# A change to a kernel

A Trainium2 kernel in raw Bass. Each change is traced through the code before it is run; then its result is given, and at the end why.

## The inputs

From the reference program:

~~~python
kernel_name = 'mk_cond_resid_d4_seqx_r8_055f47'
~~~

The reference program's inputs, by name, type and shape:

~~~text
x: float32 [8, 128, 512]
itok_B_2_6: int32 [8]
itok_B_1_7: int32 [8]
itok_B_0_23: int32 [8]
itok_Bx16_0_63: int32 [8, 16]
itok_B_207_1644: int32 [8]
L0_cond_W_gate: float32 [1376, 512]
L0_cond_W_up: float32 [1376, 512]
L0_cond_W_down: float32 [512, 1376]
L0_cond_A_gate: float32 [1, 16, 16, 512]
L0_cond_B_gate: float32 [1, 16, 1376, 16]
L0_cond_A_up: float32 [1, 16, 16, 512]
L0_cond_B_up: float32 [1, 16, 1376, 16]
L0_cond_A_down: float32 [1, 16, 16, 1376]
L0_cond_B_down: float32 [1, 16, 512, 16]
L1_cond_weight: float32 [512, 512]
L1_cond_bias: float32 [512]
L1_cond_lora_a_weights: float32 [8, 16, 512]
L1_cond_lora_b_weights: float32 [8, 512, 16]
L1_cond_scaling_factors: float32 [8]
L2_cond_W: float32 [512, 512]
L2_cond_b: float32 [512]
L2_cond_lora_As: float32 [32, 512, 16]
L2_cond_lora_Bs: float32 [32, 16, 512]
L3_cond_Wq: float32 [4096, 512]
L3_cond_Wk: float32 [1024, 512]
L3_cond_Wv: float32 [1024, 512]
L3_cond_Wo: float32 [512, 4096]
L3_cond_q_norm_w: float32 [128]
L3_cond_k_norm_w: float32 [128]
L3_cond_k_cache: float32 [64, 32, 8, 128]
L3_cond_v_cache: float32 [64, 32, 8, 128]
~~~

## The kernel

This version passes the check below. Parts that the changes do not touch are left out, as marked.

~~~python
from collections import namedtuple
from contextlib import ExitStack
import numpy as np
import concourse.bass as bass
from concourse import mybir
F32 = mybir.dt.float32
F32R = mybir.dt.float32r
I32 = mybir.dt.int32
F16 = mybir.dt.float16
ALU = mybir.AluOpType
ACT = mybir.ActivationFunctionType
AX = mybir.AxisListType
P = 128
B, S, H = 8, 128, 512
KT = H // P
R = 16
F = 1376
FT = -(-F // P)
FP = FT * P
B_TILES = ((0, 3), (3, 7), (7, 11))
BLK = 4
NT = B * S
TB = BLK * S
D, HQ, HK = 128, 32, 8
REP = HQ // HK
PAGES, PSIZE, NPP = 64, 32, 16
L = NPP * PSIZE
LT = L // P
NK = L + S
JT = NK // P
G = 2
NPAIR = HK // G
HP = G * REP
# ... lines 34 to 39 left out
FIRST = 1
# ... lines 41 to 45 left out
HALF = REP // 2
LIFT = 15.0 * float(np.log(2.0))
class Count:
    def __init__(self, sem, base=0):
        self.sem, self.base, self.n = sem, base, 0
# ... lines 51 to 53 left out
    def value(self, back=0):
        return self.base + (self.n - back)
def build_program(nc, a):
# ... lines 57 to 60 left out
    ctx = ExitStack()
    with ctx:
        def sem(name):
            return ctx.enter_context(nc.semaphore(name))
        def tensor(scope, name, shape, dt=F32):
            return scope.enter_context(nc.sbuf_tensor(name, shape, dt))
        bank = [ctx.enter_context(nc.psum_tensor(f"bank{i}", [P, 512], F32)) for i in range(2)]
        wide = [ctx.enter_context(nc.psum_tensor(f"wide{i}", [P, 1024], F32)) for i in range(2)]
        tail = [ctx.enter_context(nc.psum_tensor(f"tail{i}", [P, 512], F32)) for i in range(2)]
# ... lines 70 to 73 left out
        bits = tensor(ctx, "bits", [P, 4])
# ... lines 75 to 77 left out
        masks = tensor(ctx, "masks", [P, 4, BLK])
        adapters = tensor(ctx, "adapters", [P, 3, B], I32)
        seqlens = tensor(ctx, "seqlens", [P, B], I32)
        table = tensor(ctx, "table", [P, B, NPP], I32)
        pair_step = tensor(ctx, "pair_step", [P, 3, B // 2])
# ... lines 83 to 90 stand in the diff
        pos = tensor(ctx, "pos", [P, B])
        bias1 = tensor(ctx, "bias1", [P, KT])
        bias2 = tensor(ctx, "bias2", [P, KT])
        ss, var, rs, nt = (tensor(ctx, n, [P, NH]) for n in ("ss", "var", "rs", "nt"))
        mx, nm, den = (tensor(ctx, n, [P, HP]) for n in ("mx", "nm", "den"))
        rden, rden_rows = (tensor(ctx, n, [P, BLOCK]) for n in ("rden", "rden_rows"))
        q_scale = tensor(ctx, "q_scale", [P, 2, NH])
        tick = tensor(ctx, "tick", [P, 4])
        seq_f = tensor(ctx, "seq_f", [P, B])
        w012 = ExitStack()
# ... lines 101 to 106 stand in the diff
        s_small = sem("adapters_loaded")
        s_cache = sem("lengths_and_table_loaded")
# ... lines 109 to 115 left out
        wT = tensor(w012, "wT", [P, 2, 2, 2, KT, P], F32R)
        NB = [4 * (e - f) * 2 * P for f, e in B_TILES]
        with ExitStack() as gathered:
            b_raw = [tensor(gathered, f"b_raw{i}", [P, 4, n // 4]) for i, n in enumerate(NB)]
        with ExitStack() as split:
# ... lines 121 to 127 stand in the diff
        with ExitStack() as tokens:
            x_tok = tensor(tokens, "x_tokens", [P, B, H])
        tensor(w012, "big_space", [P, sum(NB)])
        t_hl = tensor(w012, "t_hl", [P, 2, NT], F32R)
        tm = tensor(w012, "tm", [P, 2, TB])
# ... lines 133 to 141 left out
        with ExitStack() as first:
            a_raw = tensor(first, "a_raw", [P, B, 2 * KT * R])
# ... lines 144 to 149 stand in the diff
        def flat(t, names):
# ... lines 151 to 160 stand in the diff
        s_trig = sem("angles_ready")
        s_sincos = sem("sines_ready")
# ... lines 163 to 178 left out
        s_braw = [sem(f"gate_up_b_gathered{i}") for i in range(len(B_TILES))]
# ... lines 180 to 196 left out
        s_actlo = sem("act_low_part_ready")
        s_d = sem("down_tile_used")
        s_rraw = [sem(f"{n}_rows_gathered") for n in ("down_b", "b1", "b2")]
        s_rhi = sem("b_rows_high_part_ready")
        s_rlo = sem("b_rows_low_part_ready")
# ... lines 202 to 209 left out
        s_thih = sem("a_rows_high_part_ready")
        s_tloh = sem("a_rows_low_part_ready")
        s_grp = sem("layer_out_full")
        s_x1 = sem("x_updated")
        s_xh = sem("x_updated_high_part")
        s_xl = sem("x_updated_low_part")
        s_xs = [sem(f"x_stored{c}") for c in range(2)]
        s_xlast = sem("last_samples_x_stored")
        s_tok = sem("x_tokens_ready")
        m_full = [sem(f"tokens_transposed{i}") for i in range(2)]
        m_free = [sem(f"tokens_copied{i}") for i in range(2)]
# ... lines 221 to 227 left out
        def quarter(stage, h):
            if stage == 5 and h >= 2:
                return tail[h - 2][:, :]
            return QUARTERS[(stage * KT + h) % len(QUARTERS)]
# ... lines 232 to 248 left out
        with nc.Block() as block:
            @block.sync
            def _(sp):
                pages_of, load_keys, load_rope, load_values, load_weights, turn_probs, run_attention = attention.sync(sp)
# ... lines 253 to 266 left out
                own = adapter_of(0, R)
# ... lines 268 to 287 left out
                own = adapter_of(1, 8)
# ... lines 289 to 294 left out
                own = adapter_of(2, 32)
# ... lines 296 to 321 left out
                sp.wait_ge(s_xl, 5 * KT)
# ... lines 323 to 329 left out
                sp.wait_ge(s_xl, 6 * KT)
                for i in range(B - 2, B):
# ... lines 332 to 343 stand in the diff
            def _(pool):
                prepare, low_weights, number_keys, split_keys, clear_bias, run_attention = attention.gpsimd(pool)
# ... lines 346 to 350 left out
                def gather(dst, index, src, done):
                    nc.gpsimd.indirect_dma_start(
                        dst, None, src, bass.IndirectOffsetOnAxis(ap=index, axis=0)).then_inc(done, 16)
                pool.wait_ge(s_rows, 1)
                pool.wait_ge(s_x[2 * KT - 1], 16)
# ... lines 356 to 362 stand in the diff
                for i, name in enumerate(("b_down", "b1", "b2")):
                    if i == 0:
# ... lines 365 to 372 stand in the diff
                pool.wait_ge(s_trig, 1)
                low_weights(0, 2, 4)
                pool.wait_ge(s_mask, 5)
                low_weights(0, 4, 6)
# ... lines 377 to 381 left out
                pool.wait_ge(s_xl, 5 * KT)
# ... lines 383 to 392 left out
            def _(pe):
# ... lines 394 to 466 left out
                def down_main(c, j, quarters=range(KT)):
# ... lines 468 to 470 left out
                    pe.wait_ge(s_actlo, n + 1)
                    for h in quarters:
                        if c and j == 0 and h >= 2:
                            pe.wait_ge(s_x1, h - 1)
                        for w_part, x_part in PASSES:
                            last = nc.tensor.matmul(quarter(c, h), wd_hl(j)[:, w_part, h * P:(h + 1) * P], act_hl[:, n % 2, x_part, :],
                                                    start=(j == 0 and w_part + x_part == 0), stop=False)
# ... lines 478 to 489 stand in the diff
                        if j < FT - 2:
                            down_main(c, j)
# ... lines 492 to 494 left out
                        elif j == FT - 2:
                            pe.wait_ge(s_actlo, c * FT + j + 1)
                            down_a_rows(c, j)
                            down_main(c, j, (0, 1))
                            pe.wait_ge(s_actlo, c * FT + j + 2)
# ... lines 500 to 515 left out
                def layer_quarter(stage, h, w, begun=False):
# ... lines 517 to 520 left out
                    for k in range(KT):
                        for w_part, x_part in PASSES:
                            last = nc.tensor.matmul(quarter(stage, h), w[:, w_part, k, h * P:(h + 1) * P], x_half(x_part, k, c),
                                                    start=(not begun and k == 0 and w_part + x_part == 0),
                                                    stop=(begun and k == KT - 1 and (w_part, x_part) == PASSES[-1]))
# ... lines 526 to 533 stand in the diff
                def fourth_quarter():
                    layer_quarter(5, 3, w2_hl, True).then_inc(s_grp, 1)
                for layer, (a_part, w_part_of, b_part) in enumerate(((a1_hl, w1_hl, b1_hl), (a2_hl, w2_hl, b2_hl))):
                    pe.wait_ge(s_a12lo, 2 * layer + 2)
                    for c in range(2):
                        stage = 2 * layer + 2 + c
                        pe.wait_ge(s_xl, (stage - 1) * KT)
# ... lines 541 to 556 left out
            def _(act_e):
                ac = nc.scalar
# ... lines 559 to 574 left out
                def high_b(n):
# ... lines 576 to 584 left out
                    ac.copy(b_hl[i][0:6 * R, q, :], b_raw[i][0:6 * R, q, :]).then_inc(s_bhi, 1)
                def high_silu(j):
                    for c in range(2):
# ... lines 588 to 590 left out
                        ac.activation(silu[:, c, :], gate_up_place(j, c, 0), ACT.Silu).then_inc(s_si, 1)
                def high_t():
                    for c in range(2):
                        for w in range(2):
# ... lines 595 to 603 stand in the diff
                        act_e.wait_ge(s_main, FT - 1)
                    else:
                        act_e.wait_ge(s_gu, 14 if j < 9 else 2 * FT)
                    ac.copy(wd_hl(j)[:, 0, :], w_raw[:, wd_slot(j), :]).then_inc(s_wdhi, 1)
                def high_act(n):
# ... lines 609 to 612 left out
                    else:
                        act_e.wait_ge(s_blo, len(B_STEPS))
# ... lines 615 to 620 stand in the diff
                        ac.copy(dst[:, c, :, 0:BLK * R].rearrange("p k (s r) -> p k s r", s=BLK),
                                a12_raw[i][:, c * BLK:(c + 1) * BLK].rearrange("p s k r -> p k s r")).then_inc(s_a12hi, 1)
                def high_w12(i, dst):
                    act_e.wait_ge(s_w12[i], 16)
                    act_e.wait_ge(s_d, 2 * FT if i else FT + 6)
                    ac.copy(dst[:, 0], w_raw[:, :, :]).then_inc(s_w12hi, 1)
                def high_tail(stage):
# ... lines 628 to 635 stand in the diff
                        act_e.wait_ge(s_x1, stage * KT + h + 1)
                        if h == 0:
                            act_e.wait_ge(s_grp, (stage + 1) * KT)
                        ac.copy(x_half(0, h, c), in_samples(xT[:, h, half(c)])).then_inc(s_xh, 1)
                act_e.wait_ge(s_wr[0], 16)
                ac.copy(wT[:, 0, 0, 0, :, :], w_gu[:, 0, 0]).then_inc(s_whi0, 1)
                high_x(0)
                act_e.wait_ge(s_wup, 16)
                ac.copy(wT[:, 0, 1, 0, :, :], w_gu[:, 0, 1]).then_inc(s_whi0, 1)
# ... lines 645 to 723 left out
            def _(dve):
                step = Count(s_dve)
                v = nc.vector
                def then(ins):
                    step.inc(ins)
                    dve.wait_ge(s_dve, step.value())
# ... lines 730 to 753 left out
                def low_t(c, w):
                    dve.wait_ge(s_thi, 2 * c + w + 1)
                    v.tensor_tensor(t_hl[2 * R:2 * 2 * R, w, half(c)], tm[2 * R:2 * 2 * R, w, :], t_hl[2 * R:2 * 2 * R, w, half(c)],
                                    ALU.subtract).then_inc(s_tlo, 1)
                def gated(j):
                    for c in range(2):
                        dve.wait_ge(s_si, 2 * j + c + 1)
                        v.tensor_tensor(act[:, j, half(c)], silu[:, c, :], gate_up_place(j, c, 1), ALU.mult).then_inc(s_act, 1)
                def low_down(j):
                    dve.wait_ge(s_wdhi, j + 1)
                    v.tensor_tensor(wd_hl(j)[:, 1, :], w_raw[:, wd_slot(j), :], wd_hl(j)[:, 0, :], ALU.subtract).then_inc(s_wdlo, 1)
                def low_act(n):
                    c, j = divmod(n, FT)
# ... lines 767 to 774 stand in the diff
                        parts = [dst[:, c, :, p * BLK * R:(p + 1) * BLK * R].rearrange("p k (s r) -> p k s r", s=BLK) for p in range(2)]
                        v.tensor_tensor(parts[1], a12_raw[i][:, c * BLK:(c + 1) * BLK].rearrange("p s k r -> p k s r"), parts[0],
                                        ALU.subtract).then_inc(s_a12lo, 1)
                def low_w12(i, dst):
                    dve.wait_ge(s_w12hi, i + 1)
                    v.tensor_tensor(dst[:, 1], w_raw[:, :, :], dst[:, 0], ALU.subtract).then_inc(s_w12lo, 1)
                def mask_tail(stage):
# ... lines 782 to 784 left out
                    if stage >= 2:
                        dve.wait_ge(s_tloh, stage - 1)
                    v.tensor_tensor(in_samples(tm[:, c, :]), in_samples(tail[c][:, :]),
                                    mask.rearrange("p (s o) -> p s o", o=1).to_broadcast([P, BLK, S]), ALU.mult).then_inc(s_mask, 1)
# ... lines 789 to 795 stand in the diff
                        dve.wait_ge(s_grp, stage * KT + h + 1)
                        if bias is None:
                            ins = v.tensor_tensor(xT[:, h, half(c)], quarter(stage, h), xT[:, h, half(c)], ALU.add)
                        else:
                            ins = v.scalar_tensor_tensor(xT[:, h, half(c)], quarter(stage, h), bias[:, h:h + 1], xT[:, h, half(c)], ALU.add, ALU.add)
# ... lines 801 to 806 left out
                def adapter_rows():
# ... lines 808 to 811 left out
                    v.tensor_scalar(bits[:, 0:1], lane_part[:, 1:2], 1.0 / R, None, ALU.mult)
                    v.tensor_scalar(bits[:, 1:2], lane_part[:, 2:3], 1.0 / (2 * R), None, ALU.mult)
                    v.tensor_copy(bits[:, 2:3], lane_part[:, 0:1])
                    dve.wait_ge(s_small, 16 * 3)
# ... lines 816 to 826 stand in the diff
                        v.tensor_copy(bit_hot[:, i, 1:2], bits[:, i:i + 1])
                        last = v.tensor_scalar(bit_hot[:, i, 0:1], bits[:, i:i + 1], -1.0, 1.0, ALU.mult, ALU.add)
                    then(last)
# ... lines 830 to 840 left out
                angle, turned = trig_out[:, 0, :, :], trig_out[:, 1, :, :]
# ... lines 842 to 979 left out
def build_attention(nc, a, tensor, sem, bank, wide, tail, ident, seq_f, table, prime, ss, var, rs, nt, mx, nm, den, rden, rden_rows, q_scale,
                    tick, xT, xh, x_tok, rope_all, token_place, s_x1, s_xl, s_ropemade, s_ropest, s_xs, s_xlast, s_init, m_full, m_free, s_grp,
                    x_scratch, rope_scratch, share_scratch, out):
    def place(offset, name, shape, dt=F32):
        with ExitStack() as at:
            if offset:
                tensor(at, f"before_{name}", [P, offset // 4])
            return tensor(at, name, shape, dt)
    wkvT = place(0, "wkvT", [P, 2, KT, 2 * G * D], F32R)
    wqT = [place(o, f"wq{i}T", [P, 2, KT, REP * D], F32R) for i, o in enumerate((16384, 94208))]
    w_ring = [place(32768 + i * 2048 if i < 6 else 151552 + (i - 6) * 2048, f"w_ring{i}", [P, H]) for i in range(NRING)]
    prT = [place(o, f"prT{i}", [P, REP, JT, S], F32R) for i, o in enumerate((45056, 77824))]
    vt = [place(o, f"vt{i}", [P, JT, G * D], F32R) for i, o in enumerate((55296, 88064))]
    woT = [place(o, f"woT{i}", [P, HP, H], F32R) for i, o in enumerate((61440, 118784))]
# ... lines 994 to 1000 stand in the diff
    k_raw = place(155648, "k_raw", [P, NPP, G, PSIZE])
    xTb = place(159744, "xTb", [P, 2, KT, S], F32R)
    bias = place(168960, "bias", [P, NK])
    kT = place(172032, "kT", [P, G, NK], F32R)
    kT_low = place(177152, "kT_low", [P, G, NK], F32R)
    qk = place(182272, "qk", [P, G, D])
# ... lines 1007 to 1013 left out
    v_raw = place(200704, "v_raw", [P, JT, G * D])
# ... lines 1015 to 1026 left out
    s_wl = [sem(f"weight_chunk_loaded{i}") for i in range(NRING)]
    s_whi = sem("weight_chunk_high_part_ready")
# ... lines 1029 to 1034 stand in the diff
    s_kc = sem("new_keys_copied")
    s_q0 = sem("first_queries_multiplied")
    s_q1 = sem("second_queries_begun")
    s_rope = sem("rotated")
# ... lines 1039 to 1053 left out
    s_laststored = sem("last_out_stored")
    s_ohi = sem("values_high_part_copied")
# ... lines 1056 to 1062 stand in the diff
    s_seen = sem("probs_seen_by_sync")
    c_full = [sem(f"chunk_full{i}") for i in range(2)]
# ... lines 1065 to 1067 left out
    NSTEP = 16
# ... lines 1069 to 1112 left out
    def gpsimd(pool):
# ... lines 1114 to 1143 left out
        def low_weights(pair, first, end):
            for i in range(first, end):
                pool.wait_ge(s_whi, chunks_done(pair, i + 1))
                nc.gpsimd.tensor_tensor(weight_place(i, 1), w_ring[i % NRING][:, :], weight_place(i, 0), ALU.subtract).then_inc(s_wlo, 1)
# ... lines 1148 to 1155 left out
        def split_values(u, n, high_too):
            if high_too:
                pool.wait_ge(s_vnew, u + 1)
                pool.wait_ge(s_v, u * (16 * NPP) + 16 * NPP)
                pool.wait_ge(s_pv, u * G + FIRST)
                carry(n)
                nc.gpsimd.tensor_copy(vt[0][:, :, :], v_raw[:, :, :]).then_inc(s_vhi, 1)
                pool.wait_ge(s_vhi, u + 1)
            else:
                pool.wait_ge(s_vhi, u + 1)
                carry(n)
            nc.gpsimd.tensor_tensor(vt[1][:, :, :], v_raw[:, :, :], vt[0][:, :, :], ALU.subtract).then_inc(s_vs, 1)
        def halve(u, n, k, first_turn, rest_too):
# ... lines 1169 to 1179 stand in the diff
                pool.wait_ge(s_th[0], u + 1)
                pool.wait_ge(s_tl, u * 2 + 1)
            carry(n)
            nc.gpsimd.tensor_copy(prT[1][:, k * HALF:(k + 1) * HALF].rearrange("p h j q -> p (h j) q"), turned[k][1]).then_inc(s_tl, 1)
        def turn(pair, b, n, share, then_x, extra=None, rest_low=None, left=()):
            u = unit(pair, b)
            own = chunk_pair(pair, extra)
            first_turn = extra and share is None
# ... lines 1188 to 1210 left out
            if first_turn:
                pool.wait_ge(s_grp, 6 * KT)
                clear_bias()
            share_room(u, share is not None)
            if first_turn:
                rest_low(2)
# ... lines 1217 to 1230 stand in the diff
                    low_weights(own, 6, 8)
                elif extra == "out":
                    low_weights(own, 4 * KT, 4 * KT + 1)
                halve(u, n + 1, 0, False, not extra)
                if extra == "next":
                    low_weights(own, 2 * KT, 2 * KT + 2)
                elif extra == "out":
                    low_weights(own, 4 * KT + 1, 4 * KT + 3)
                halve(u, n + 2, 1, False, not extra and then_x is not None)
                if extra == "next":
                    low_weights(own, 2 * KT + 2, 3 * KT)
# ... lines 1242 to 1251 stand in the diff
            turn(0, 0, 1, None, 1, "out", rest_low)
            turn(0, 1, 7, None, 2, left=LEFT)
# ... lines 1254 to 1268 left out
    def sync(sp):
# ... lines 1270 to 1282 left out
        def load_values(pair, b, pages):
            sp.wait_ge(s_vs, unit(pair, b) + FIRST)
# ... lines 1285 to 1288 left out
        def load_weights(pair, first, end):
            for i in range(first, end):
                if not isinstance(pair, int) or i >= NRING:
# ... lines 1292 to 1310 stand in the diff
            load_rope(pair, b)
            turn_probs(unit(pair, b) - 1)
# ... lines 1313 to 1342 left out
    def tensor_engine(pe, rest):
        def turn(pair, b, before, front, back, share, extra, projected, ahead):
            n, u, w = unit(pair, b), unit(pair, b - 1), unit(pair, b - 2)
            full = [Count(c, before[i]) for i, c in enumerate(c_full)]
            def begin(i):
                pe.wait_ge(c_free[i], full[i].value() + FIRST)
            first_turn = isinstance(b, int) and b == 0
# ... lines 1350 to 1457 left out
            if back:
                for k in range(2):
                    pe.wait_ge(s_th[k], u + 1)
                pe.wait_ge(s_vs, u + 1 + FIRST)
                pe.wait_ge(s_o, u * G + FIRST)
                highs = sums(0, range(JT), (0, 1), 0)
                if front:
                    sums(0, (0, 1), (0,), 1)
                    probs_wide(1, 0)
                else:
                    highs.then_inc(s_ph, 1)
                    sums(0, range(JT), (0,), 1).then_inc(s_pv, 1)
            if front:
                if not back:
                    rest.fourth_quarter()
                pe.wait_ge(s_rope, n * G + 2 + FIRST)
# ... lines 1474 to 1510 left out
    def scalar(act):
        ac = nc.scalar
# ... lines 1513 to 1515 left out
        def turn(pair, b, before, front, back, share, extra, projected, ahead, rest):
# ... lines 1517 to 1521 left out
            def squares(i, h0, m, first=None):
                for h in range(m):
                    head = bank[i][:, h * D:(h + 1) * D]
                    if m == G:
                        to = head
                    else:
                        to = (wide[0][:, i * H:(i + 1) * H] if back else first_squares[:, i, :])[:, h * D:(h + 1) * D]
                    last = ac.activation(to, head, ACT.Square, accum_out=ss[:, h0 + h:h0 + h + 1])
                    if h == 0 and first:
                        last.then_inc(first, 1)
                last.then_inc(c_free[i], 1)
            def high(bank_no, nth, dst, src):
                act.wait_ge(c_full[bank_no], before[bank_no] + nth)
                ac.copy(dst, src).then_inc(s_high, 1)
            def high_probs(w):
                act.wait_ge(t_full[w], u + 1)
                if not front:
# ... lines 1539 to 1548 stand in the diff
                act.wait_ge(s_norm, u * G + g + 1)
                ac.copy(oT[:, g, 0, :], tail[g][:, :]).then_inc(s_ohi, 1)
            def probs(h):
                return pr[h - REP][:, :] if h >= REP else (raw if back else raw0)[:, h, :]
            def high_values():
                act.wait_ge(s_vnew, n + 1)
                act.wait_ge(s_v, n * (16 * NPP) + 16 * NPP)
                act.wait_ge(s_pv, n * G + FIRST)
                ac.copy(vt[0][:, :, :], v_raw[:, :, :]).then_inc(s_vhi, 1)
# ... lines 1558 to 1568 left out
            def store_shares():
                act.wait_ge(s_rden, u * 2 + 2)
                for i in range(P // BLOCK):
                    act.dma_start(share_scratch[:, i * BLOCK:(i + 1) * BLOCK], rden_rows[i * BLOCK:i * BLOCK + HP, :]).then_inc(s_den, 16)
            def spread_shares():
                act.wait_ge(s_den, u * (16 * P // BLOCK) + 16 * P // BLOCK)
                act.wait_ge(s_turned[0][1], u * 16 + 16)
# ... lines 1576 to 1599 stand in the diff
                if not back:
                    act.wait_ge(s_xs[0], 16 * BLK)
                    for i in range(3 * KT, 4 * KT):
# ... lines 1603 to 1609 stand in the diff
                act.wait_ge(s_y, w + 1)
                ac.copy(y[:, :], tail[1][:, :]).then_inc(s_yadd, 1)
# ... lines 1612 to 1636 left out
            if front:
                for h in range(HP):
                    for i in late(extra, h):
                        high_weights(chunk_pair(pair, extra), i)
                    exponential(h)
                    if back and h == 0:
# ... lines 1643 to 1649 stand in the diff
            if not back:
                act.wait_ge(s_xlast, 16 * (B // 4))
                act.wait_ge(s_xs[1], 16 * (BLK - 2))
        def first_rope():
            ac.copy(rope[:, :, :], rope_all[:, 0].rearrange("p i j d -> p (i j) d")).then_inc(s_ropel, 16)
# ... lines 1655 to 1657 left out
    def vector(dve, rest):
        v = nc.vector
        half = D // 2
        def turn(pair, b, before, front, back, share, extra, projected, ahead):
            n, u = unit(pair, b), unit(pair, b - 1)
            full1 = Count(c_full[1], before[1])
            at = Count(s_step, n * NSTEP)
            def then(ins):
                at.inc(ins)
                dve.wait_ge(s_step, at.value())
# ... lines 1668 to 1687 left out
            def rotate(h0, m0, kinds):
                for k0, m, kind, q in kinds:
                    o, s = ra[:, k0:k0 + m, :], spare[:, k0 - h0:k0 - h0 + m, :]
                    cos_w, sin_w = (rope[:, 2 * kind + i:2 * kind + i + 1, :] for i in range(2))
                    v.tensor_tensor(o, q, cos_w.to_broadcast([P, m, D]), ALU.mult)
                    v.tensor_tensor(s[:, :, 0:half], q[:, :, half:D], sin_w[:, :, 0:half].to_broadcast([P, m, half]), ALU.mult)
                    last = v.tensor_tensor(s[:, :, half:D], q[:, :, 0:half], sin_w[:, :, half:D].to_broadcast([P, m, half]), ALU.mult)
                    if k0 == 0:
                        last.then_inc(s_q0, 1)
                then(last)
                return v.tensor_tensor(ra[:, h0:h0 + m0, :], ra[:, h0:h0 + m0, :], spare[:, 0:m0, :], ALU.add)
            keys_in_psum = tail[0][:, 0:G * D].rearrange("p (h d) -> p h d", d=D)
            first_q, second_q = (bank[i][:, :].rearrange("p (h d) -> p h d", d=D) for i in (1, 0))
            def low_probs(w):
                if not front:
                    dve.wait_ge(s_pv, u * G + 1 + FIRST)
                dve.wait_ge(s_phi, u * 3 + w + 1)
                low, high_part = (t[:, :, 2 * w:2 * w + 2, :].rearrange("p h j q -> p j h q") for t in (prT[1], prT[0]))
                v.tensor_tensor(low, wide[w][:, :].rearrange("p (j h q) -> p j h q", j=2, h=REP), high_part, ALU.subtract).then_inc(t_free[w], 1)
            def low_new():
                dve.wait_ge(s_phi, u * 3 + 3)
                v.tensor_tensor(prT[1][:, :, JT - 1, :], bank[0][:, :].rearrange("p (h q) -> p h q", h=REP), prT[0][:, :, JT - 1, :],
# ... lines 1710 to 1717 stand in the diff
                dve.wait_ge(s_high, n * NHIGH + nth)
                v.tensor_tensor(dst, src, high_part, ALU.subtract).then_inc(c_free[i], 1)
            def mask_max(h):
                dve.wait_ge(s_sfull, n * HP + h + 1 + HP)
# ... lines 1722 to 1735 left out
            def normalise(g):
                dve.wait_ge(s_pv, u * G + g + 1 + FIRST)
                dve.wait_ge(s_spread, u * 16 + 16)
                v.tensor_tensor(tail[g][:, :], tail[g][:, :], spread[:, g, :], ALU.mult).then_inc(s_norm, 1)
            def low_values(g):
                dve.wait_ge(s_ohi, u * G + g + 1)
                v.tensor_tensor(oT[:, g, 1, :], tail[g][:, :], oT[:, g, 0, :], ALU.subtract).then_inc(s_o, 1)
            if front:
# ... lines 1744 to 1750 stand in the diff
                dve.wait_ge(c_free[0], before[0] + 2 + FIRST)
                rotate(REP + G, REP, ((REP + G, REP, 0, second_q),)).then_inc(s_rope, 1)
            if front:
# ... lines 1754 to 1758 left out
                v.tensor_tensor(keys, keys, root[:, REP:REP + G].rearrange("p (h o) -> p h o", o=1).to_broadcast([P, G, D]), ALU.mult).then_inc(s_rope, 1)
# ... lines 1760 to 1787 left out
            if front:
                for h in range(HP):
# ... lines 1790 to 1795 left out
                        low_values(1)
                    if not back and h < 2:
# ... lines 1798 to 1805 stand in the diff
    return Attention(sync, gpsimd, tensor_engine, scalar, vector)
_NAMES = ["itok_B_2_6", "itok_B_1_7", "itok_B_0_23", "itok_Bx16_0_63", "itok_B_207_1644",
# ... lines 1808 to 1810 left out
def laid_out(inputs):
# ... lines 1812 to 1829 left out
    both = np.stack([features(get(f"L0_cond_{n}")[0].transpose(0, 2, 1)).reshape(-1, FT, P) for n in ("B_gate", "B_up")], axis=2)
    for i, (first, end) in enumerate(B_TILES):
# ... lines 1832 to 1838 left out
    for pair in range(NPAIR):
        heads, group = slice(pair * HP * D, (pair + 1) * HP * D), slice(pair * G * D, (pair + 1) * G * D)
# ... lines 1841 to 1856 left out
~~~

## The check

Each version is built for the chip and then run in the instruction-level simulator with its race detector on. The run must end, and the outputs must be finite and agree with the reference within bounds. A version can fail by a data race, a semaphore race, a deadlock, NaN or inf, wrong values, a read of memory that it has not written, or a refusal by the build. The simulator fills memory that was never written with NaN and refuses most reads of bytes that still belong to an earlier tile.

## Change 1, to the kernel above

~~~diff
--- before.py
+++ after.py
@@ -83,8 +83,7 @@
         own_pair = tensor(ctx, "own_pair", [P, 3, B // 2])
         half_step = tensor(ctx, "half_step", [P, 3, 2])
         own_half = tensor(ctx, "own_half", [P, 3, 2])
-        row_pair = tensor(ctx, "row_pair", [P, B // 2], I32)
-        row_half = tensor(ctx, "row_half", [P, 3, 2], I32)
+        row_pair = tensor(ctx, "row_pair", [P, 3, B // 2], I32)
         slot_half = tensor(ctx, "slot_half", [P, 2], I32)
         scale1 = tensor(ctx, "scale1", [P, 2])
         prime = tensor(ctx, "prime", [P, 20])
@@ -101,6 +100,12 @@
         with ExitStack() as before_act:
             tensor(before_act, "before_a_hl", [P, 5 * NT])
             a_hl = tensor(before_act, "a_hl", [P, 2 * KT, B // 2, 4, 2 * R], F32R)
+        rows_raw = [None] * 3
+        for i, tile in ((1, 0), (2, 6)):
+            with ExitStack() as used_up:
+                if tile:
+                    tensor(used_up, f"before_b{i}_rows", [P, tile * NT])
+                rows_raw[i] = tensor(used_up, f"b{i}_rows", [P, B // 2, H])
         arena = tensor(w012, "arena", [P, FT * NT])
         act = arena[:, :].rearrange("p (j n) -> p j n", j=FT)
         s_const = sem("constants_made")
@@ -121,7 +126,7 @@
             b_hl = [tensor(split, f"b_hl{i}", [P, 4, n // 4], F32R) for i, n in enumerate(NB)]
         with ExitStack() as weights:
             wd_rest = tensor(weights, "wd_rest", [P, FT - 2, 2, H], F32R)
-            bd_hl = tensor(weights, "bd_hl", [P, 2, 2, H], F32R)
+            bd_hl = tensor(weights, "bd_hl", [P, B // 2, H], F32R)
         with ExitStack() as layers:
             w1_hl = tensor(layers, "w1_hl", [P, 2, KT, H], F32R)
             w2_hl = tensor(layers, "w2_hl", [P, 2, KT, H], F32R)
@@ -144,6 +149,8 @@
         with ExitStack() as ring:
             act_hl = tensor(ring, "act_hl", [P, 2, 2, TB], F32R)
         tensor(w012, "act_space", [P, 4 * TB])
+        with ExitStack() as adapter_rows_at:
+            rows_raw[0] = tensor(adapter_rows_at, "b_down_rows", [P, B // 2, H])
         ad_raw = tensor(w012, "ad_raw", [P, B, FT * R])
         a1_hl = tensor(w012, "a1_hl", [P, 2, KT, P], F32R)
         w012.close()
@@ -151,10 +158,10 @@
             return t.rearrange(f"p {names} -> p ({names})")
         w_gu = flat(w_raw[:, :, :], "s h").rearrange("p (s w k c) -> p s w k c", s=2, w=2, k=KT)
         wd_first = flat(wT[:, 1], "w i k c").rearrange("p (t i h) -> p t i h", t=2, i=2)
-        b1_hl, b2_hl = (flat(wT[:, i], "w i k c").rearrange("p (c i h) -> p c i h", c=2, i=2) for i in range(2))
+        b1_hl, b2_hl = (flat(wT[:, i], "w i k c").rearrange("p (q h) -> p q h", q=B // 2) for i in range(2))
         a2_hl = flat(act_hl[:, 0], "i n").rearrange("p (c k m) -> p c k m", c=2, k=KT)
-        th = flat(t_hl[:, :, :], "w n").rearrange("p (c i n) -> p c i n", c=2, i=2)
-        rows_raw = flat(ad_raw[:, :, :], "b n")[:, 0:2 * H].rearrange("p (c h) -> p c h", c=2)
+        th = t_hl[:, 0, :].rearrange("p (c q n) -> p c q n", c=2, q=2)
+        tm_of = tm[:, :, :].rearrange("p c (q n) -> p c q n", q=2)
         a12_raw = [silu[:, i, :].rearrange("p (b k r) -> p b k r", b=B, k=KT) for i in range(2)]
         rope_all = x_tok[:, :, :].rearrange("p b (i j d) -> p b i j d", i=2, j=2)
         s_in = sem("norm_weights_loaded")
@@ -332,12 +339,12 @@
                     store_x(i, s_xlast)
                 for i in range(BLK, B - 2):
                     store_x(i, s_xs[1])
+                sp.wait_ge(s_xs[1], 16 * (BLK - 2))
+                sp.wait_ge(s_xlast, 16 * (B // 4))
+                turn_probs(0, True)
                 for i in range(BLK, B):
                     sp.wait_ge(m_free[i % 2], i // 2 + 1)
                     sp.dma_start(out[i], x_tok[:, i, :]).then_inc(s_init[1], 16)
-                sp.wait_ge(s_xs[1], 16 * (BLK - 2))
-                sp.wait_ge(s_xlast, 16 * (B // 4))
-                turn_probs(0, True)
                 load_values(0, 1, pages)
                 run_attention()
             @block.gpsimd
@@ -356,7 +363,7 @@
                 for i, q in B_STEPS:
                     if i and q == 0:
                         pool.wait_ge(s_braw[i - 1], 16 * (B // 2))
-                    gather(b_raw[i][:, q, :], row_pair[:, q:q + 1], a[f"b_gate_up{i}"], s_braw[i])
+                    gather(b_raw[i][:, q, :], row_pair[:, 0, q:q + 1], a[f"b_gate_up{i}"], s_braw[i])
                 pool.wait_ge(s_warm, 1)
                 for c in range(2):
                     gather(scale1[:, c:c + 1], slot_half[:, c:c + 1], a["L1_cond_scaling_factors"].rearrange("(a o) -> a o", o=1), s_scale)
@@ -365,8 +372,9 @@
                         pool.wait_ge(s_adlo, 2)
                     else:
                         pool.wait_ge(s_rlo, i)
-                    for c in range(2):
-                        gather(rows_raw[:, c, :], row_half[:, i, c:c + 1], a[name], s_rraw[i])
+                        pool.wait_ge(s_actlo, FT + (2, 8)[i - 1])
+                    for q in range(B // 2):
+                        gather(rows_raw[i][:, q, :], row_pair[:, i, q:q + 1], a[name], s_rraw[i])
                 prepare()
                 pool.wait_ge(s_mask, 4)
                 low_weights(0, 0, 2)
@@ -478,12 +486,14 @@
                     return last
                 def down_a_rows(c, j):
                     return a_rows(c, ad_hl[:, j, c, :], lambda i: act_hl[:, (c * FT + j) % 2, i, :], j == 0, j == FT - 1)
+                def b_pairs(stage, h, b, begins):
+                    c = stage % 2
+                    for q in range(2):
+                        last = nc.tensor.matmul(quarter(stage, h)[:, q * 2 * S:(q + 1) * 2 * S], b[:, 2 * c + q, h * P:(h + 1) * P], th[:, c, q, :],
+                                                start=(begins and q == 0), stop=(not begins and q == 1))
+                    return last
                 def b_rows(stage, h, b):
-                    c = stage % 2
-                    for part in range(2):
-                        last = nc.tensor.matmul(quarter(stage, h), b[:, c, part, h * P:(h + 1) * P], th[:, c, part, :],
-                                                start=False, stop=(part == 1))
-                    last.then_inc(s_grp, 1)
+                    b_pairs(stage, h, b, False).then_inc(s_grp, 1)
                 pe.wait_ge(s_adlo, 2)
                 for c in range(2):
                     for j in range(FT):
@@ -526,8 +536,7 @@
                     return last
                 def fourth_rows():
                     pe.wait_ge(s_mask, 6)
-                    for part in range(2):
-                        nc.tensor.matmul(quarter(5, 3), b2_hl[:, 1, part, 3 * P:4 * P], th[:, 1, part, :], start=(part == 0), stop=False)
+                    b_pairs(5, 3, b2_hl, True)
                 def third_quarter():
                     layer_quarter(5, 2, w2_hl)
                     b_rows(5, 2, b2_hl)
@@ -595,9 +604,8 @@
                             act_e.wait_ge(s_tm, 2 * c + w + 1)
                             ac.copy(t_hl[:, w, half(c)], tm[:, w, :]).then_inc(s_thi, 1)
                 def high_rows(i, dst):
-                    act_e.wait_ge(s_rraw[i], 32)
-                    ac.copy(dst[:, :, 0, :], rows_raw[:, :, :]).then_inc(s_rhi, 1)
-                    ac.copy(dst[4 * R:8 * R, :, 1, :], rows_raw[4 * R:8 * R, :, :]).then_inc(s_rhi, 1)
+                    act_e.wait_ge(s_rraw[i], 16 * (B // 2))
+                    ac.copy(dst[:, :, :], rows_raw[i][:, :, :]).then_inc(s_rhi, 1)
                 def high_down(j):
                     act_e.wait_ge(s_wdr[wd_slot(j)], 16 * (j // 4 + 1) if j >= 2 else 16)
                     if j < 2:
@@ -615,6 +623,7 @@
                     ac.copy(act_hl[:, n % 2, 0, :], act[:, j, half(c)]).then_inc(s_acthi, 1)
                 def high_a12(i, dst):
                     act_e.wait_ge(s_a12[i], 16 * B)
+                    act_e.wait_ge(s_rlo, 1)
                     if i:
                         act_e.wait_ge(s_d, 2 * FT)
                     for c in range(2):
@@ -628,8 +637,12 @@
                     act_e.wait_ge(s_mask, stage + 1)
                     if stage >= 2:
                         act_e.wait_ge(s_grp, (stage - 1) * KT)
-                    ac.copy(th[0:4 * R, stage % 2, 0, :], tm[0:4 * R, stage % 2, :]).then_inc(s_thih, 1)
-                    ac.copy(th[:, stage % 2, 1, :], tm[:, stage % 2, :]).then_inc(s_thih, 1)
+                    c = stage % 2
+                    ac.copy(th[:, c], tm_of[:, c]).then_inc(s_thih, 1)
+                    act_e.wait_ge(s_thih, 2 * stage + 1)
+                    for q, to in enumerate((6 * R, 4 * R)):
+                        last = ac.copy(th[to:to + 2 * R, c, q, :], tm_of[2 * R * q:2 * R * (q + 1), c, q, :])
+                    last.then_inc(s_thih, 1)
                 def updated(stage):
                     c = stage % 2
                     for h in range(KT):
@@ -767,8 +780,12 @@
                     dve.wait_ge(s_acthi, n + 1)
                     v.tensor_tensor(act_hl[:, n % 2, 1, :], act[:, j, half(c)], act_hl[:, n % 2, 0, :], ALU.subtract).then_inc(s_actlo, 1)
                 def low_rows(i, dst):
-                    dve.wait_ge(s_rhi, 2 * i + 2)
-                    v.tensor_tensor(dst[0:4 * R, :, 1, :], rows_raw[0:4 * R, :, :], dst[0:4 * R, :, 0, :], ALU.subtract).then_inc(s_rlo, 1)
+                    dve.wait_ge(s_rhi, i + 1)
+                    raw_of, of = (t.rearrange("p (c q) h -> p c q h", q=2) for t in (rows_raw[i][:, :, :], dst[:, :, :]))
+                    for q, at in enumerate((6 * R, 4 * R)):
+                        place_of = of[at:at + 2 * R, :, q, :]
+                        last = v.tensor_tensor(place_of, raw_of[at:at + 2 * R, :, q, :], place_of, ALU.subtract)
+                    last.then_inc(s_rlo, 1)
                 def low_a12(i, dst):
                     for c in range(2):
                         dve.wait_ge(s_a12hi, 2 * i + c + 1)
@@ -789,7 +806,10 @@
                 def low_tail(stage):
                     c = stage % 2
                     dve.wait_ge(s_thih, 2 * stage + 2)
-                    v.tensor_tensor(th[4 * R:8 * R, c, 0, :], tm[0:4 * R, c, :], th[0:4 * R, c, 0, :], ALU.subtract).then_inc(s_tloh, 1)
+                    for q in range(2):
+                        at, to = 2 * R * q, 2 * R * (1 - q)
+                        last = v.tensor_tensor(th[to:to + 2 * R, c, q, :], tm_of[at:at + 2 * R, c, q, :], th[at:at + 2 * R, c, q, :], ALU.subtract)
+                    last.then_inc(s_tloh, 1)
                 def update(stage, bias, quarters=range(KT)):
                     c = stage % 2
                     for h in quarters:
@@ -816,11 +836,10 @@
                     two = adapters[:, :, :].rearrange("p i (q t) -> p i q t", t=2)
                     then(v.tensor_tensor(pair_step[:, :, :], two[:, :, :, 1], two[:, :, :, 0], ALU.subtract))
                     then(v.scalar_tensor_tensor(own_pair[:, :, :], pair_step[:, :, :], bits[:, 0:1], two[:, :, :, 0], ALU.mult, ALU.add))
-                    v.tensor_scalar(row_pair[:, :], own_pair[:, 0, :], float(R), bits[:, 2:3], ALU.mult, ALU.add)
+                    v.tensor_scalar(row_pair[:, 0:3, :], own_pair[:, :, :], float(R), bits[:, 2:3], ALU.mult, ALU.add)
                     four = own_pair[:, :, :].rearrange("p i (c t) -> p i c t", t=2)
                     then(v.tensor_tensor(half_step[:, :, :], four[:, :, :, 1], four[:, :, :, 0], ALU.subtract))
                     then(v.scalar_tensor_tensor(own_half[:, :, :], half_step[:, :, :], bits[:, 1:2], four[:, :, :, 0], ALU.mult, ALU.add))
-                    v.tensor_scalar(row_half[:, :, :], own_half[:, :, :], float(R), bits[:, 2:3], ALU.mult, ALU.add)
                     v.tensor_copy(slot_half[:, :], own_half[:, 1, :]).then_inc(s_rows, 1)
                 def row_masks():
                     for i in range(2):
@@ -994,7 +1013,7 @@
     oT = place(110592, "oT", [P, G, 2, REP * S], F32R)
     pr = [place(135168 + h * 2560 if h < 6 else 163840 + (h - 6) * 2560, f"pr{h}", [P, NK]) for h in range(REP, HP)]
     raw0, raw = (place(o, n, [P, REP, NK]) for n, o in (("first_raw", 135168), ("raw", 45056)))
-    parts0, parts = ([place(o + i * 5120, f"{n}{i}", [P, 2, HALF, NK], F16) for i in range(2)] for n, o in (("first_parts", 45056), ("parts", 135168)))
+    parts0, parts = ([place(o, f"{n}{i}", [P, 2, HALF, NK], F16) for i, o in enumerate(at)] for n, at in (("first_parts", (110592, 50176)), ("parts", (135168, 140288))))
     turned0 = place(82944, "turned0", [P, 2, HALF * JT, S], F16)
     turned = [[turned0[:, 0], turned0[:, 1]], [place(o, f"turned1_{i}", [P, HALF * JT, S], F16)[:, :, :] for i, o in enumerate((183296, 205824))]]
     spread = place(135168, "spread", [P, G, REP * S])
@@ -1029,6 +1048,7 @@
     s_wlo = sem("weight_chunk_low_part_ready")
     s_yfree = sem("last_share_stored")
     s_vnew = sem("new_values_copied")
+    s_vheld = sem("second_units_new_values_held")
     s_vhi = sem("values_high_part_ready")
     s_vs = sem("values_split")
     s_phi = sem("probs_high_part_ready")
@@ -1056,7 +1076,7 @@
     t_full = [sem(f"probs_transposed{i}") for i in range(2)]
     t_free = [sem(f"probs_copied{i}") for i in range(2)]
     s_half = sem("probs_first_part_ready")
-    s_rest = sem("probs_second_part_ready")
+    s_rest = [sem(f"probs_second_part_ready{k}") for k in range(2)]
     s_turned = [[sem(f"probs_part{i}_turned{k}") for i in range(2)] for k in range(2)]
     s_th = [sem(f"turned_probs_high_part_ready{k}") for k in range(2)]
     s_tl = sem("turned_probs_low_part_ready")
@@ -1169,11 +1189,13 @@
             pool.wait_ge(s_exp, u * HP + HALF * (k + 1))
             carry(n)
             src, dst = (raw0, parts0) if first_turn else (raw, parts)
-            heads = src[:, k * HALF:(k + 1) * HALF, :]
-            nc.gpsimd.tensor_copy(dst[k][:, 0], heads).then_inc(s_half, 1)
+            nc.gpsimd.tensor_copy(dst[k][:, 0], src[:, k * HALF:(k + 1) * HALF, :]).then_inc(s_half, 1)
             if rest_too:
-                pool.wait_ge(s_half, u * 2 + k + 1)
-                nc.gpsimd.tensor_tensor(dst[k][:, 1], heads, dst[k][:, 0], ALU.subtract).then_inc(s_rest, HALF)
+                make_rest(u, k, first_turn)
+        def make_rest(u, k, first_turn):
+            pool.wait_ge(s_half, u * 2 + k + 1)
+            src, dst = (raw0, parts0) if first_turn else (raw, parts)
+            nc.gpsimd.tensor_tensor(dst[k][:, 1], src[:, k * HALF:(k + 1) * HALF, :], dst[k][:, 0], ALU.subtract).then_inc(s_rest[k], HALF)
         def low_turned(u, n, k):
             pool.wait_ge(s_turned[k][1], u * 16 + 16)
             if k:
@@ -1217,14 +1239,14 @@
                 rest_low(3)
                 pool.wait_ge(s_init[0], 16 * BLK)
                 pool.wait_ge(s_step, u * NSTEP + MASKED)
-                low_weights(own, 3 * KT, 3 * KT + 2)
+                halve(u, n, 0, True, False)
                 for i in range(2):
                     pool.wait_ge(m_full[i], B // 2)
                 pool.wait_ge(s_xlast, 16 * (B // 4))
-                split_values(u, n, True)
+                halve(u, n + 1, 1, True, False)
                 for k in range(2):
-                    halve(u, n + 1 + k, k, True, False)
-                low_weights(own, 3 * KT + 2, 4 * KT)
+                    make_rest(u, k, True)
+                split_values(u, n + 2, False)
             else:
                 split_values(u, n, not extra)
                 if extra == "next":
@@ -1242,10 +1264,11 @@
                 elif extra == "out":
                     low_weights(own, 4 * KT + 3, NCHUNK)
             low_turned(u, n + 3, 0)
+            low_turned(u, n + 4, 1)
             if first_turn:
+                low_weights(own, 3 * KT, 4 * KT)
                 pool.wait_ge(s_init[1], 16 * BLK)
                 low_weights(own, 4 * KT, LEFT[0])
-            low_turned(u, n + 4, 1)
         LEFT = (NCHUNK - 2, NCHUNK)
         MASKED = NSTEP
         def run(rest_low):
@@ -1292,19 +1315,18 @@
                     sp.wait_ge(s_wlo, room(pair, i))
                 chunk = a["pair_weights"][pair * NCHUNK + i] if isinstance(pair, int) else a["pair_weights"][bass.ds(pair * NCHUNK + i, 1)].rearrange("o p n -> (o p) n")
                 sp.dma_start(w_ring[i % NRING][:, :], chunk).then_inc(s_wl[i % NRING], 16)
-        def turn_probs(u, first_turn=False):
-            src = parts0 if first_turn else parts
-            for k in range(2):
-                if k:
+        def turn_probs(u, firsts_ahead=False):
+            src = parts0 if isinstance(u, int) and u == 0 else parts
+            for k, i in ((0, 0), (1, 0), (0, 1), (1, 1)) if firsts_ahead else ((0, 0), (0, 1), (1, 0), (1, 1)):
+                if (k, i) == (1, 0):
                     sp.wait_ge(s_sfull, u * HP + 2 * HP)
                     sp.sem_inc(s_seen, 1)
-                for i in range(2):
-                    if i:
-                        sp.wait_ge(s_rest, u * REP + HALF * (k + 1))
-                    else:
-                        sp.wait_ge(s_half, u * 2 + k + 1)
-                    sp.sem_inc(s_seen, 1)
-                    sp.dma_start_transpose(turned[k][i], src[k][:, i].rearrange("p h n -> p (h n)")).then_inc(s_turned[k][i], 16)
+                if i:
+                    sp.wait_ge(s_rest[k], u * HALF + HALF)
+                else:
+                    sp.wait_ge(s_half, u * 2 + k + 1)
+                sp.sem_inc(s_seen, 1)
+                sp.dma_start_transpose(turned[k][i], src[k][:, i].rearrange("p h n -> p (h n)")).then_inc(s_turned[k][i], 16)
         def load_unit(site, pair, b):
             pages = pages_of(site, b)
             load_keys(pair, b, pages)
@@ -1539,10 +1561,10 @@
                     act.wait_ge(s_ph, 1)
                 ac.copy(prT[0][:, :, 2 * w:2 * w + 2, :].rearrange("p h j q -> p j h q"),
                         wide[w][:, :].rearrange("p (j h q) -> p j h q", j=2, h=REP)).then_inc(s_phi, 1)
-            def high_turned(of, k, swapped):
+            def high_turned(of, k, first_probs):
                 act.wait_ge(s_turned[k][0], of * 16 + 16)
-                act.wait_ge(s_rest, of * REP + HALF * (k + 1))
-                if swapped:
+                act.wait_ge(s_rest[k], of * HALF + HALF)
+                if k and first_probs:
                     act.wait_ge(s_turned[k][1], 16)
                 ac.copy(prT[0][:, k * HALF:(k + 1) * HALF].rearrange("p h j q -> p (h j) q"), turned[k][0]).then_inc(s_th[k], 1)
             def copy_values(g):
@@ -1576,24 +1598,35 @@
                 act.dma_start(spread[:, :, :].rearrange("p g n -> p (g n)"),
                               share_scratch.rearrange("(o h) p -> o (h p)", o=1).to_broadcast([P, HP * P])).then_inc(s_spread, 16)
             keys_in_psum = tail[0][:, 0:G * D].rearrange("p (h d) -> p h d", d=D)
-            def new_keys_values(n):
+            def new_keys_values(n, first_unit=False):
                 arrive()
-                act.wait_ge(s_vs, n + FIRST)
-                ac.copy(v_raw[:, LT, :], bank[0][:, G * D:2 * G * D]).then_inc(s_vnew, 1)
+                if first_unit or back:
+                    act.wait_ge(s_vs, n + FIRST)
+                    ac.copy(v_raw[:, LT, :], bank[0][:, G * D:2 * G * D]).then_inc(s_vnew, 1)
+                else:
+                    act.wait_ge(s_rope, n * G + FIRST)
+                    ac.copy(qk[:, :, :], bank[0][:, G * D:2 * G * D].rearrange("p (h d) -> p h d", d=D)).then_inc(s_vheld, 1)
                 act.wait_ge(s_rope, n * G + FIRST)
                 if back:
                     act.wait_ge(s_o, u * G + 1 + FIRST)
-                ac.copy(keys_in_psum if back else qk[:, :, :], bank[0][:, 0:G * D].rearrange("p (h d) -> p h d", d=D)).then_inc(s_kc, 1)
+                elif not first_unit:
+                    act.wait_ge(m_free[0], B // 2)
+                ac.copy(qk[:, :, :] if first_unit else keys_in_psum, bank[0][:, 0:G * D].rearrange("p (h d) -> p h d", d=D)).then_inc(s_kc, 1)
                 act.wait_ge(s_kc, n + 1)
                 squares(0, REP, G)
             if projected:
                 full0.n += 1
             elif front:
-                new_keys_values(n)
+                new_keys_values(n, True)
                 rest.token(2)
             if front:
                 act.wait_ge(s_q0, n + 1)
                 squares(1, 0, REP)
+                if back and not share:
+                    act.wait_ge(s_vheld, 1)
+                    act.wait_ge(s_vs, n + FIRST)
+                    ac.copy(v_raw[:, LT, :], qk[:, :, :].rearrange("p h d -> p (h d)")).then_inc(s_vnew, 1)
+                    high_turned(u, 1, True)
                 early(0)
                 arrive()
                 squares(0, REP + G, REP, s_q1)
@@ -1603,7 +1636,8 @@
                         high_weights(pair, i)
             if back:
                 store_shares()
-                high_turned(u, 1, not share)
+                if share or not front:
+                    high_turned(u, 1, False)
             early(1)
             if share:
                 act.wait_ge(s_yfree, n)
@@ -1643,7 +1677,12 @@
                         copy_values(1)
                     if not back and h in (1, 3):
                         rest.token(h + 3)
-                    if ahead and h == (REP + 1 if back else HP - 1):
+                    if not back and h == REP:
+                        for i in range(2):
+                            act.wait_ge(m_full[i], B // 2)
+                        act.wait_ge(s_xl, 6 * KT)
+                        high_values()
+                    if ahead and h == REP + 1:
                         full0.n = (TURN if back else FRONT)[0]
                         new_keys_values(n + 1)
                 high_turned(n, 0, not back)
@@ -1710,8 +1749,8 @@
                                 ALU.subtract).then_inc(c_free[0], 1)
             def rest_of(h):
                 dve.wait_ge(s_half, n * 2 + h // HALF + 1)
-                first, second = ((parts if back else parts0)[h // HALF][:, i, h % HALF, :] for i in range(2))
-                v.tensor_tensor(second, (raw if back else raw0)[:, h, :], first, ALU.subtract).then_inc(s_rest, 1)
+                first, second = (parts[h // HALF][:, i, h % HALF, :] for i in range(2))
+                v.tensor_tensor(second, raw[:, h, :], first, ALU.subtract).then_inc(s_rest[h // HALF], 1)
             def halves(t):
                 return t.rearrange("p (c k) -> p c k", c=2)
             def low(nth, i, dst, src, high_part):
@@ -1744,7 +1783,7 @@
                 arrive()
                 dve.wait_ge(s_ropel, n * 16 + 16)
                 dve.wait_ge(s_kc, n + 1)
-                then(rotate(0, REP + G, ((0, REP, 0, first_q), (REP, G, 1, keys_in_psum if share else qk[:, :, :]))))
+                then(rotate(0, REP + G, ((0, REP, 0, first_q), (REP, G, 1, keys_in_psum if back else qk[:, :, :]))))
             if back:
                 shares()
             else:
@@ -1798,8 +1837,12 @@
                         rest.low_x(h)
                     if not back and h in (2, 4):
                         rest.token(h + 3)
-                for h in range(0 if extra or not back else REP if ahead else HALF, REP):
-                    rest_of(h)
+                    if back and extra and h in (REP + 1, HP - 1):
+                        for i in range(HALF):
+                            rest_of((h - REP - 1) // 2 * HALF + i)
+                    if back and not ahead and h == HP - 1:
+                        for i in range(HALF, REP):
+                            rest_of(i)
                 assert at.n == NSTEP, at.n
         dve.wait_ge(s_keyno, 3)
         turns(dve, turn)
~~~

### Trace

1. Hunks in order.
- `row_pair` grows to [P,3,4] and `row_half` goes.
- `rows_raw` becomes three [P,4,512] tensors: 1 and 2 over the arena (0 and 24576), 0 over `ad_raw`/`a1_hl`.
- `bd_hl`, `b1_hl`, `b2_hl` become [P,4,H]; `th` becomes `t_hl[:,0]` as (c q n).
- sync: `turn_probs(0, True)` moves ahead of the last `out` stores.
- gathers: four per matrix, with a wait on `s_actlo`.
- PE: `b_pairs`, 256 columns per matmul.
- ACT/DVE: `high_rows`, `low_rows`, `high_tail`, `low_tail`, `high_a12`.
- attention: `parts0` at 110592 and 50176; `s_vheld`; `s_rest` split in two; `halve`/`make_rest`; pool first turn reordered.
- transposes: new order for the first unit.
- ACT: `high_turned`, `new_keys_values`, an early `high_turned(u, 1, True)`, `high_values` in turn 0, `ahead` at h = 5.
- DVE: keys read from `keys_in_psum if back`; `rest_of` moved into the head loop.

2. Do the B rows still multiply the right terms? Tail rows are part*64 + s*16 + r, masked by sample. For q=0, rows 0:32 and 64:96 are live. `high_tail` copies all, then puts the high part of rows 0:32 at 96:128; `low_tail` puts the low part at 32:64. `low_rows` makes rows 96:128 of B low. For q=1 the live rows are 32:64 and 96:128; the duplicate goes to 64:96, the low part to 0:32, and B is low at 64:96. These are the same four products as before. `bits[:, 0:1]` selects by the 16-bit of the lane, so `row_pair` repeats every 32 partitions. Values are right.

3. Are the operands legal? DVE inputs in `low_rows` both start at 96 or 64, and in `low_tail` both at 0 or 32. The shared starting quadrant avoids the mixed-quadrant case. ACT's repeated write to `th` is held by `act_e.wait_ge(s_thih, 2 * stage + 1)`.

4. Does `start` on only 256 columns leave stale sums in `fourth_rows`? The Trainium skill's PSUM page says the clear covers the whole 2 KiB bank, so the q=1 matmul finds clear bits and overwrites. Later matmuls add. Closed.

5. Are the new raw rows safe? `rows_raw[1]` is 8192 bytes, act tiles 0 and 1. The gather waits `s_actlo` for FT+2, meaning n up to FT+1, or c=1, j=1. `rows_raw[2]` is tiles 6 and 7, and FT+8 covers j=7. `rows_raw[0]` spans `ad_raw` (5632 bytes) and 2560 bytes of `a1_hl`; `act_e.wait_ge(s_rlo, 1)` in `high_a12` covers that. The reuse of arena bytes by `wkvT` and `wq0T`, and the ACT/DVE call order of the row helpers, are partly left out; the printed waits show no fault.

6. Does `parts0[0]` at 110592..115712 hit something live? The arena ends at 45056, `wT` at 118784, `big_space` at 163840, `t_hl` at 172032, `tm` at 176128. `th` now uses 163840..167936, clear of it; `parts0[0]` lies in `wT[:, 1]`, which held `b2_hl`. Pool passed `s_grp` 6*KT, after the last `b2_hl` matmuls. `parts0[1]` at 50176 lies in the second half of `prT[0]`; `if k and first_probs` waits `s_turned[1][1]` before it is overwritten. Closed.

7. Do `s_rest[k]` counts match? REP=4, HALF=2. Turn 0: `make_rest` adds 2 to each. A turn with back and extra: h=5 calls `rest_of(0)`, `rest_of(1)`; h=7 calls 2 and 3. Otherwise pool adds 2 per part, with the last k=1 done by DVE when not `ahead`. Each unit gives 2 per semaphore, and waits use `u * HALF + HALF`. Closed.

8. Does the reordering deadlock turn 0? Pool's halves need exponentials up to h=3. ACT at h=4 waits `m_full`, both 4, and `s_xl` 6*KT; DVE's token 7 comes at its own h=4. Pool's `split_values(u, n + 2, False)` needs `s_vhi`, which ACT raises at h=4. Sync needs `s_half` 2, `s_sfull` 16 and the rests. No printed cycle. The body of `high_weights` is left out.

9. Are held values safe? `qk` is rewritten after `s_rope` reaches G+FIRST = 3, when unit 0's rotation is finished. In turn 1 ACT waits `s_vheld` and `s_vs` 2 before copying them to `v_raw`. Closed.

10. Unit 1's keys formerly sat in `qk` during turn 1, because the `ahead` call in turn 0 had `back` false. Now `qk[:, :, :] if first_unit else keys_in_psum` puts them in `tail[0][:, 0:256]`. The write waits `m_free[0]` for 4, so token 6 is gone. The read is DVE's rotate in turn 1: `(REP, G, 1, keys_in_psum if back else qk[:, :, :])`.

11. Who writes `tail[0]` next? `normalise(0)` and `copy_values` read the value sums of g=0 from `tail[0]`, so PE's `sums(0, range(JT), (0, 1), 0)` for u=0 writes it in this same turn 1. Its printed waits are `s_th[k]` ≥ 1, `s_vs` ≥ 2, and `s_o` ≥ FIRST. What orders the key read before it?

12. In a turn with `share`, `high_turned(u, 1, False)` follows `store_shares()`, which waits `s_rden`. DVE's `shares()` runs after `then(rotate(...))`, so `s_th[1]` implies that the keys have been read. In turn 1 this path is replaced: `if back and not share:` runs `high_turned(u, 1, True)` right after `squares(1, 0, REP)`. The only turn-1 DVE signal before it is `act.wait_ge(s_q0, n + 1)`.

13. Does `s_q0` cover the keys? In `rotate` the kinds are queries with k0=0 first, keys with k0=REP=4 second, and `if k0 == 0: last.then_inc(s_q0, 1)`. The three key multiplications come after the increment. `s_vs` 2, `s_turned[1][...]` and `s_rest[1]` all belong to unit 0's pool and sync work. `s_th[0]` was raised at the end of turn 0. `s_o` is only its initial value. PE's `s_rope` wait stands after the sums.

14. Could `c_free` help? `begin(i)` waits on `c_free`. For bank 1 it is raised by ACT's squares after `s_q0`, and for bank 0 by the key squares and the second-query squares, none of which waits for DVE's key reads. PE's lines 1350 to 1457 are left out and could hold another wait; no printed one does. On the printed lines PE's write into `tail[0]` and DVE's reads of it are unordered, in the same bank and quadrants. The PSUM page calls for a semaphore per bank × quadrant here.

15. Weighing: the tail arithmetic, rest counts and overlays close. The strongest fault is the move of the second unit's keys into `tail[0]` together with the earlier `s_th[1]`, which drops the implied order through `s_rden`. ACT's extra work may hide it in time, but a race detector goes by ordering. An unseen PE wait is the main way out. The forecast is a data race on that bank.

Verdict before the run: it fails with a data race (chance of passing: 40 in 100).

### Result

The version failed with a data race.

~~~text
PsumBankConflict: PSUM bank conflict (core 0): PE WRITE(wide0) and the earlier Activation WRITE(wide0) both use PSUM bank 2, partitions 0-31, and nothing orders them: the earlier instruction is Activation instruction #240 and engine PE is only synchronized with Activation instructions through #236.
Prior Instruction I-8560 : ACT Activation out=[dt.float32@wide0_set+384:[[1024, 128], [1, 128]], dt.float32@ss_set+9:[[10, 128], [1, 1]]] in=[dt.float32@bank0_set+384:[[512, 128], [1, 128]], 0, 1, 0] func=ActivationFunctionType.Square  update:S[chunk_free0]++1
Current Instruction I-4453 :  PE Matmult wait:S[probs_copied0]>=1 out=[dt.float32@wide0_set:[[1024, 128], [1, 128]]] in=[dt.float32@ident_set:[[128, 128], [1, 128]], dt.float32@pr4_set:[[640, 128], [1, 128]]] start_tensor_calc=True stop_tensor_calc=True is_transpose=True tile_size=(128, 128) tile_position=(0, 0) 
~~~

## Trying a fix

PE #I-4453, a transpose of `pr4`, writes `wide0` in bank 2. Activation #240 is head 3 of the second-query squares: its `ss` column is 9 = REP+G+3. Likely the matmul belongs to `probs_wide(1, 0)`, behind PE's `s_th[k]` waits. `high_turned(u, 1, True)` raises `s_th[1]` before the four writes of `squares(0, REP + G, REP, s_q1)`, #237 to #240 by count, so PE's knowledge ends at #236. Before the change `high_turned` followed those squares and `store_shares()`. The change's early call set this off. Steps 12 and 13 blame the same call for another pair, key reads against sums in `tail[0]`. The repair tried here raises `s_th[1]` after both. A move behind only the squares would leave the key reads open; behind `store_shares()`, `s_rden` covers them too.

~~~diff
--- before.py
+++ after.py
@@ -1627,5 +1627,4 @@
                     act.wait_ge(s_vs, n + FIRST)
                     ac.copy(v_raw[:, LT, :], qk[:, :, :].rearrange("p h d -> p (h d)")).then_inc(s_vnew, 1)
-                    high_turned(u, 1, True)
                 early(0)
                 arrive()
@@ -1637,6 +1636,5 @@
             if back:
                 store_shares()
-                if share or not front:
-                    high_turned(u, 1, False)
+                high_turned(u, 1, front and not share)
             early(1)
             if share:
~~~

In turn 1 `s_th[1]` again follows the squares in ACT order and DVE's key rotation through `s_rden`, so both PSUM pairs are ordered. The wait on `s_turned[1][1]` before overwriting `parts0[1]` stays, and each unit still raises `s_th[1]` once. Held values still move early. Nothing printed before `store_shares()` needs `s_th[1]`, so a deadlock looks unlikely. The larger risk is a second fault in the new overlays or left-out PE lines. Chance of passing: 72 in 100.

The patched version passed the check.

The pass bears out that the early `s_th[1]` was the fault; the patched version was not run on a chip. The patch cures it but adds more order than the report needs: in turn 1 all sums, not only the transpose, now wait for the squares and `s_rden`. It gives up the early `high_turned` overlap. "would leave the key reads open" is a guess at left-out PE lines: no run reported that pair. That the transpose stands in `probs_wide(1, 0)`, and that `early(0)` adds no Activation instruction between the copy and the squares, also rest on left-out lines.

## Why change 1 failed

The deciding rule comes from the message and the Trainium skill's PSUM page: two engines' accesses to one bank × quadrant need a semaphore. Before the change the late place of `high_turned` made PE's `pe.wait_ge(s_th[k], u + 1)` for k = 1 cover the squares as well. The transpose's own wait, on `t_free[0]`, is raised on the printed lines by DVE's `low_probs`, not by the squares.

By that page an actual overlap on a chip raises `PSUM_COLLISION` and mostly drops the ScalarE write; whether the two overlap in time was not run.

The trace in hindsight. The trace reached the outcome by a wrong cause. Step 12 found the decisive move but followed it only to the keys in `tail[0]`. Step 14 named the "second-query squares" without asking where they write: with `back` set, `wide[0]`.

Step 15 is false in its forecast, "a data race on that bank", which means the bank of `tail[0]`. The reported pair is PE and Activation on wide0, in bank 2.

The patched version keeps the key lines but also puts the sums behind `s_rden`, so its pass does not settle whether `tail[0]` was ordered before. Steps 11 and 14 rested on the left-out `sums` and PE lines.

To carry over. When a semaphore-raising copy is moved earlier on its engine, list every instruction it used to follow, scratch writes to PSUM included, and check that what a wait on that semaphore releases is still ordered against each of them that it conflicts with.
